# A change to a kernel

A Trainium2 kernel in raw Bass. Each change is traced through the code before it is run; then its result is given, and at the end why.

## The inputs

The reference program's inputs, by name, type and shape:

~~~text
x: float32 [1, 4096, 512]
ctx_1024: float32 [1, 3202, 512]
g_xattn: float32 [1]
g_ffn: float32 [1]
L0_xattn_w_sim: float32 [1536]
L0_xattn_b_sim: float32 [1]
L0_xattn_W_qv: float32 [2048, 512]
L0_xattn_b_qv: float32 [512]
L0_ffn_w_router: float32 [512, 8]
L0_ffn_b_router: float32 [8]
L0_ffn_w1: float32 [8, 512, 2048]
L0_ffn_b1: float32 [8, 2048]
L0_ffn_w2: float32 [8, 2048, 512]
L0_ffn_b2: float32 [8, 512]
~~~

## The kernel

This version passes the check below. Parts that the changes do not touch are left out, as marked.

~~~python
from contextlib import ExitStack
import concourse.bass as bass
from concourse import mybir
ALU = mybir.AluOpType
ACT = mybir.ActivationFunctionType
F32 = mybir.dt.float32
F16 = mybir.dt.float16
I32 = mybir.dt.int32
U32 = mybir.dt.uint32
AX = mybir.AxisListType
RMAX = bass.bass_isa.ReduceOp.max
P = 128
# ... lines 13 to 15 left out
LN_SCALE = 2.0 ** 10
P_SCALE = 2.0 ** 15
# ... lines 18 to 20 left out
NEVER = -1e30
class Steps:
    def __init__(self, eng, sem, call, per, start=0):
        self.eng, self.sem, self.per, self.n = eng, sem, per, 0
        self.base = call * per + start
    def step(self, instruction):
        instruction.then_inc(self.sem, 1)
        self.n += 1
        assert self.n <= self.per
    def wait(self):
        self.eng.wait_ge(self.sem, self.base + self.n)
    def link(self, instruction):
        self.step(instruction)
        self.wait()
# ... lines 35 to 40 left out
def cutter(arena):
    off = [0]
    def take(shape, dtype, at=None):
        n = 1
        for s in shape:
            n *= s
        words = n * (2 if dtype == F16 else 4) // 4
        a = off[0] if at is None else at
        if at is None:
            off[0] += words
        assert a + words <= arena.shape[1], (a + words, arena.shape)
        v = arena[:, a:a + words]
        if dtype != F32:
            v = v.bitcast(dtype)
        names = "abcdef"[:len(shape)]
        if len(shape) > 1:
            v = v.rearrange(f"p ({' '.join(names)}) -> p {' '.join(names)}",
                            **{names[i]: shape[i] for i in range(1, len(shape))})
        return v
    return take, off
class ExpertWeights:
    CH = 8
    SK = 6
    def __init__(self, nc, st, arena, at, w1, b1, w2):
        def sem(name):
            return st.enter_context(nc.semaphore(name))
        self.w1, self.b1, self.w2 = w1, b1, w2
        self.E, self.D, self.F = E, D, F = w1.shape
        self.KD, self.KF = D // P, F // P
        take, _ = cutter(arena[:, at:])
        self.w1s = take([2, self.KD * F], F16)
        self.w2s = None
        self.raw = take([self.KD * F], F32)
# ... lines 74 to 84 left out
    def load(self, sp, e, second):
        D, F, KF = self.D, self.F, self.KF
# ... lines 87 to 145 left out
class MergeOperands:
    def __init__(self, nc, st, arena, at, NB, w_qv, b_qv, g_x, g_f, w_r, b_r, hc):
        def sem(name):
            return st.enter_context(nc.semaphore(name))
        self.w_qv, self.b_qv, self.g_x, self.g_f, self.w_r, self.b_r, self.hc = w_qv, b_qv, g_x, g_f, w_r, b_r, hc
        self.D = D = w_qv.shape[1]
        self.KD = KD = D // P
        self.FT = FT = 3 * KD
        E = w_r.shape[1]
        take, off = cutter(arena)
# ... lines 156 to 164 left out
        take, _ = cutter(arena[:, at:])
# ... lines 166 to 174 left out
        self.w_loaded = [sem(f"w_loaded_{n}") for n in range(4)]
        self.p_loaded, self.mx_done, self.mx_router, self.mx_all, self.prep, self.w_hi, self.w_lo, self.t_done = (
            sem(s) for s in ("p_loaded", "mx_done", "mx_router", "mx_all", "prep", "w_hi", "w_lo", "t_done"))
        self.f_loaded = [sem("f_loaded_0"), sem("f_loaded_1")]
        self.x_loaded = [sem("x2_loaded_0"), sem("x2_loaded_1")]
        self.y_done = sem("y_done")
    def load_block(self, sp, x, feats, b, v):
        rows = bass.ds(b * 256, 256)
        sp.dma_start(self.ft[v].rearrange("p f s k i -> p (f s k i)"),
                     feats[bass.ds(b, 1)].rearrange("o p f c -> (o p) (f c)")).then_inc(self.f_loaded[v], 16)
        sp.dma_start(self.x2[v], x[rows, :].rearrange("(q p) d -> p q d", p=P)).then_inc(self.x_loaded[v], 16)
    def load_small(self, sp):
        sp.dma_start(self.bqb, self.b_qv.partition_broadcast(P)).then_inc(self.p_loaded, 16)
        sp.dma_start(self.brb, self.b_r.partition_broadcast(P)).then_inc(self.p_loaded, 16)
        sp.dma_start(self.gx, self.g_x.partition_broadcast(P)).then_inc(self.p_loaded, 16)
        sp.dma_start(self.gf, self.g_f.partition_broadcast(P)).then_inc(self.p_loaded, 16)
# ... lines 191 to 196 left out
    def sum_part(self, act, n):
        act.wait_ge(self.w_loaded[n], 16)
        size = self.KD * self.D
        act.activation(self.Wt.rearrange("p c s d -> p (c s d)")[:, 0:size],
                       self.W.rearrange("p c d -> p (c d)")[:, n * size:(n + 1) * size], ACT.Abs,
                       accum_out=self.mx[:, n:n + 1]).then_inc(self.mx_done, 1)
# ... lines 203 to 216 left out
        s.link(dve.scalar_tensor_tensor(out=t1[:, 0:1], in0=mx[:, 3:4], scalar=32.0, in1=mx[:, 0:1],
                                        op0=ALU.mult, op1=ALU.add))
        s.link(dve.tensor_scalar(t1[:, 0:1], t1[:, 0:1], 1 / LN_SCALE, TINY, ALU.mult, ALU.max))
        s.link(dve.scalar_tensor_tensor(out=t1[:, 1:2], in0=mx[:, 2:3], scalar=32.0, in1=mx[:, 1:2],
                                        op0=ALU.mult, op1=ALU.max))
        s.link(dve.scalar_tensor_tensor(out=u, in0=t1[:, 1:2], scalar=cinv, in1=t1[:, 0:1],
                                        op0=ALU.mult, op1=ALU.max))
# ... lines 224 to 235 left out
        s.step(dve.scalar_tensor_tensor(out=wrs[:, :, 1, :], in0=wr, scalar=rsc[:, 0:1], in1=wrs[:, :, 0, :],
                                        op0=ALU.mult, op1=ALU.subtract))
# ... lines 238 to 261 left out
    def merge(self, pe, q, out):
        pe.wait_ge(self.f_loaded[0], 16)
        for k in range(self.FT):
            pe.wait_ge(self.w_lo, k + 1)
            for s, r in ((0, 0), (0, 1), (1, 0)):
                mm = pe.matmul(out[:, q, :], self.ft[0][:, k // self.KD, s, k % self.KD, q * P:(q + 1) * P],
                               self.Wt[:, k, r, :], start=(k + s + r == 0), stop=(k == self.FT - 1 and s == 1))
        mm.then_inc(self.y_done, 1)
    def low(self, dve, k):
        dve.wait_ge(self.w_hi, k + 1)
        dve.scalar_tensor_tensor(out=self.Wt[:, k, 1, :], in0=self.W[:, k, :],
                                 scalar=self.sc3[:, k // self.KD:k // self.KD + 1],
                                 in1=self.Wt[:, k, 0, :], op0=ALU.mult, op1=ALU.subtract).then_inc(self.w_lo, 1)
def attention(nc, ps, arena, cst, x, ctx, w_sim, b_sim, feats, rows, hc_out, mg):
    D = x.shape[1]
    KD = D // P
    NI, J = x.shape[0], ctx.shape[0]
    IB = 256
    NB = NI // IB
    QT = IB // P
    JT = -(-J // P)
    NP = JT // 2
    FT = mg.FT
    JR = J - (JT - 1) * P
    AHEAD = 5
# ... lines 287 to 297 stand in the diff
    at = off[0]
    ctxN = take([JT, 2, D], F16)
    raw = take([JT, D], F32, at)
    prob = take([3, 2, 2, IB], F16)
    M = take([2, IB], F32)
    Mc = take([IB], F32)
    Mb = take([2, IB], F32)
    L = take([2, IB], F32)
# ... lines 306 to 318 stand in the diff
    wq = take([2, KD], F32)
    wmx = take([2], F32)
    bound, qp2, qscale = take([1], F32), take([1], F32), take([1], F32)
# ... lines 322 to 335 stand in the diff
    psS_first = ps[:, 0:2, :]
    psA = ps[:, 2:6, 0:IB]
    psT = [ps[:, 2 + h, :].bitcast(F16).rearrange("p (c i) -> p c i", i=P) for h in range(2)]
    psE = ps[:, 6, :].bitcast(F16).rearrange("p (c i) -> p c i", i=P)
    psL = ps[:, 6, 0:IB]
    psC = ps[:, 7, :]
    with ExitStack() as st:
        def sem(name):
            return st.enter_context(nc.semaphore(name))
        const_loaded, made, tail_zero, tail_loaded, setup = (sem(s) for s in (
            "const_loaded", "made", "tail_zero", "tail_loaded", "setup"))
        GROUPS = 5
        GT = (JT - 1) // GROUPS
        assert GT * GROUPS == JT - 1
        ctx_loaded = [sem(f"ctx_loaded_{g}") for g in range(GROUPS)]
        g_step, g_all, q_all = (sem(s) for s in ("g_step", "g_all", "q_all"))
        c_hi, c_lo, c_kept, ct_done, ct_act, ct_dve = (sem(s) for s in (
            "c_hi", "c_lo", "c_kept", "ct_done", "ct_act", "ct_dve"))
        x_loaded, ln_step, ln_sd, ln_hi, ln_t, et_ready, et_out, q_step, q_hi = (sem(s) for s in (
            "x_loaded", "ln_step", "ln_sd", "ln_hi", "ln_t", "et_ready", "et_out", "q_step", "q_hi"))
        qk_done, scores_ready, max_done, sub_done, exp_done, hi_done, p_ready, slot_free, av_done = (
            sem(s) for s in ("qk_done", "scores_ready", "max_done", "sub_done", "exp_done",
                             "hi_done", "p_ready", "slot_free", "av_done"))
# ... lines 359 to 371 stand in the diff
                sp.dma_start(xs, x[bass.ds(b * IB, IB), :].rearrange("(q p) d -> p q d", p=P))\
                    .then_inc(x_loaded, 16)
            def store_e(b):
                sp.wait_ge(et_ready, QT * b + QT)
                sp.dma_start(feats[bass.ds(b, 1), :, 0, :].rearrange("o p c -> (o p) c"),
                             eT[:, bass.ds(b % 2, 1)].rearrange("p o s k i -> p (o s k i)"))\
                    .then_inc(et_out, 16)
                sp.wait_ge(et_out, 16 * b + 16)
            def store_f(c):
                sp.wait_ge(f_lo, KD * c + KD)
                sp.dma_start(feats[bass.ds(c, 1), :, 1:3, :].rearrange("o p f c -> (o p) (f c)"),
# ... lines 383 to 389 stand in the diff
                             ctx[g * GT * P:(g + 1) * GT * P, :].rearrange("(j p) d -> p j d", p=P))\
                    .then_inc(ctx_loaded[g], 16)
                if g == 0:
                    with nc.allow_non_contiguous_dma("two columns of w_sim, once"):
                        for n in (1, 2):
                            sp.dma_start(wcol[:, n - 1, :], w_sim[n * D:(n + 1) * D].rearrange("(k p) -> p k", p=P))\
# ... lines 396 to 412 stand in the diff
                store_e(b)
                store_f(b - 2)
            store_f(NB - 3)
            store_e(NB - 1)
            sp.wait_ge(qk_done, NP * NB)
            mg.load_weights(sp)
            store_f(NB - 2)
            sp.wait_ge(e_step, EK * NB)
            sp.wait_ge(ln_step, LK * NB)
            sp.wait_ge(ln_t, QT * NB)
            mg.load_block(sp, x, feats, 0, 0)
# ... lines 424 to 443 stand in the diff
            pool.partition_all_reduce(wmx, wmx, P, RMAX).then_inc(q_all, 1)
            pool.wait_ge(g_step, 1)
# ... lines 446 to 448 left out
        def _(dve):
            def norm_stats(b):
                s = Steps(dve, ln_step, b, LK)
                dve.wait_ge(x_loaded, 16 * b + 16)
                for q in range(QT):
                    s.step(dve.bn_stats(stats[:, q, :], xs[:, q, :]))
                s.wait()
# ... lines 456 to 458 left out
            def norm(b):
                s = Steps(dve, ln_step, b, LK)
# ... lines 461 to 463 left out
                for q in range(QT):
                    s.step(dve.tensor_scalar(xs[:, q, :], xs[:, q, :], mv[:, q, 0:1], rs[:, q:q + 1],
                                             ALU.subtract, ALU.mult))
            def norm_lo(b):
                s = Steps(dve, ln_step, b, LK)
                s.n = 3 * QT + 1
# ... lines 470 to 481 stand in the diff
                et = eT[:, bass.ds(b % 2, 1)].rearrange("p o s k i -> p (o s) k i")[:, :, :, q * P:(q + 1) * P]
                dve.wait_ge(et_ready, QT * b + q + 1)
                if q:
                    s.wait()
                s.link(dve.tensor_tensor(es, et[:, 0], et[:, 1], ALU.add))
                for k in range(KD):
                    s.step(dve.tensor_scalar(es[:, k, :], es[:, k, :], wq[:, 1, k:k + 1], wq[:, 0, k:k + 1],
                                             ALU.mult, ALU.add))
            def query_lo(b, q):
                s = Steps(dve, q_step, b, QK)
                s.n = q * (KD + 2) + KD + 1
                dve.wait_ge(q_hi, QT * b + q + 1)
                s.step(dve.tensor_tensor(qT[:, 1, :, q * P:(q + 1) * P], es, qT[:, 0, :, q * P:(q + 1) * P],
# ... lines 495 to 499 left out
            def running_max(b, t):
                n = b * NP + t
                dve.wait_ge(scores_ready, n + 3)
                if t == 0:
                    dve.tensor_copy(M, slot_of(n)).then_inc(max_done, 1)
                else:
                    dve.wait_ge(max_done, n)
                    dve.tensor_tensor(M, M, slot_of(n), ALU.max).then_inc(max_done, 1)
            def slot_of(a):
                return S[:, bass.ds(a % SLOTS, 1)].rearrange("p o h i -> p (o h) i")
            def split_pair(t):
                for h in range(2):
                    j = 2 * t + h
                    dve.wait_ge(c_hi, j + 1)
                    dve.scalar_tensor_tensor(out=ch[:, h, 1, :], in0=raw[:, j, :], scalar=gscale[:, 0:1],
                                             in1=ch[:, h, 0, :], op0=ALU.mult, op1=ALU.subtract)\
                       .then_inc(c_lo, 1)
# ... lines 517 to 529 stand in the diff
                dve.scalar_tensor_tensor(out=pr[:, 1], in0=slot_of(a), scalar=P_SCALE, in1=pr[:, 0],
                                         op0=ALU.mult, op1=ALU.subtract).then_inc(p_ready, 1)
                if first:
                    dve.tensor_copy(L, slot_of(a)).then_inc(slot_free, 1)
                else:
                    dve.wait_ge(slot_free, SLOTS + a)
                    dve.tensor_tensor(L, L, slot_of(a), ALU.add).then_inc(slot_free, 1)
            def fold_sums(c):
                dve.wait_ge(slot_free, SLOTS + NP * (c + 1))
                dve.tensor_tensor(Lh, L[:, 0, :], L[:, 1, :], ALU.add).then_inc(l_ready, 1)
            def merge_maxima(c):
                dve.wait_ge(max_done, NP * (c + 1))
                dve.tensor_tensor(Mc, M[:, 0, :], M[:, 1, :], ALU.max).then_inc(merge_done, 1)
            def maxima(c):
                dve.wait_ge(mT_done, c + 1)
# ... lines 545 to 554 stand in the diff
                s.link(dve.reciprocal(R, psL))
                dve.wait_ge(av_done, NP * (c + 1) + 3)
                for k in range(KD):
                    s.step(dve.scalar_tensor_tensor(out=hq[:, k, :], in0=psA[:, k, :], scalar=1 / P_SCALE,
                                                    in1=R, op0=ALU.mult, op1=ALU.mult))
            def products(c, k):
                dve.wait_ge(acc_step, ACK * (c + 1))
                dve.wait_ge(e_step, EK * (c + 1))
                if k >= 2:
                    dve.wait_ge(f_lo, KD * c + k - 1)
                dve.scalar_tensor_tensor(out=ehs[:, k % 2, :], in0=hq[:, k, :], scalar=1 / LN_SCALE / 32,
# ... lines 566 to 578 left out
            def pool_part(c, k):
# ... lines 580 to 582 left out
                if k:
                    s.wait()
# ... lines 585 to 589 left out
            def pool_update(c):
                s = Steps(dve, hc_step, c, HK)
                s.n = 3
                dve.wait_ge(e_step, EK * (c + 1))
# ... lines 594 to 598 left out
            def iteration(b, first=False, last=False, norms=True):
                dve.wait_ge(mb_ready, b)
                a0 = NP * (b - 1)
                subtract(a0)
# ... lines 603 to 606 left out
                subtract(a0 + 1)
                subtract(a0 + 2)
                if not last:
                    running_max(b, 1)
                low_and_sum(a0, True)
                pool_top(b - 1)
                if not last:
# ... lines 614 to 621 stand in the diff
                        running_max(b, t + AHEAD - 1)
                    if not first and t < KD:
                        products(b - 2, t)
# ... lines 625 to 637 left out
                    if not last:
                        if t == 8:
                            merge_maxima(b)
# ... lines 641 to 646 stand in the diff
                            query_lo(b + 1, (t - 10) // 2)
                    if t + 1 == NP:
# ... lines 649 to 655 left out
                            mg.fold_hc(dve)
            dve.sem_inc(slot_free, SLOTS)
# ... lines 658 to 664 stand in the diff
            norm_stats(0)
            s = Steps(dve, setup, 0, 11)
            s.n = 5
            dve.wait_ge(q_all, 1)
            s.link(dve.scalar_tensor_tensor(out=bound, in0=wmx[:, 1:2], scalar=32.0, in1=wmx[:, 0:1],
                                            op0=ALU.mult, op1=ALU.add))
            s.link(dve.tensor_scalar(bound, bound, TINY, None, ALU.max))
            scale_of(s, qscale, qp2, bound)
# ... lines 673 to 679 stand in the diff
                                  apply_absolute_value=True)
                if g == 0:
                    for q in range(QT):
                        query(0, q)
                        query_lo(0, q)
            dve.wait_ge(tail_loaded, 16)
            dve.tensor_reduce(cmax[:, JT - 1:JT], raw[:, JT - 1, :], AX.X, ALU.max,
                              apply_absolute_value=True).then_inc(setup, 1)
            dve.wait_ge(setup, 12)
            s = Steps(dve, g_step, 0, 6)
            s.step(dve.tensor_reduce(gmax, cmax, AX.X, ALU.max))
# ... lines 691 to 694 left out
            s.link(dve.tensor_scalar(sinv, qp2, cinv_g, 2.0 ** -TOP, ALU.mult, ALU.mult))
            split_pair(0)
            for t in range(NP):
                if t + 1 < NP:
# ... lines 699 to 704 left out
                    norm(1)
                if t == 4:
# ... lines 707 to 712 stand in the diff
            query(1, 1)
            query_lo(1, 1)
# ... lines 715 to 719 left out
            for k in range(FT):
                mg.low(dve, k)
# ... lines 722 to 727 left out
        def _(act):
            def split_pair(t):
                for h in range(2):
                    j = 2 * t + h
                    if t:
                        act.wait_ge(ct_done, j + 1)
                        act.wait_ge(c_kept, j - 1)
                    act.activation(ch[:, h, 0, :], raw[:, j, :], ACT.Identity, bias=zero[:, 0:1],
                                   scale=gscale[:, 0:1]).then_inc(c_hi, 1)
# ... lines 737 to 744 left out
            def norm_hi(b):
                for q in range(QT):
                    act.wait_ge(ln_step, LK * b + 2 * QT + 2 + q)
                    act.copy(eh[:, q, 0, :], xs[:, q, :]).then_inc(ln_hi, 1)
            def norm_turned(b, q, old):
                if old and q == 0:
                    act.wait_ge(et_out, 16 * (b - 1))
                    act.wait_ge(e_step, EK * (b - 1))
                et = eT[:, bass.ds(b % 2, 1)].rearrange("p o s k i -> p (o s k) i")
                act.wait_ge(ln_t, QT * b + q + 1)
                act.copy(et[:, :, q * P:(q + 1) * P], psE).then_inc(et_ready, 1)
            def query_hi(b, q, old):
                if old and q == 0:
                    act.wait_ge(qk_done, NP * b)
                act.wait_ge(q_step, QK * b + (KD + 2) * q + KD + 1)
                act.copy(qT[:, 0, :, q * P:(q + 1) * P], es).then_inc(q_hi, 1)
            def scores(b, t):
                n = b * NP + t
                act.wait_ge(qk_done, n + 1)
                act.wait_ge(slot_free, n + 1)
                slot = S[:, bass.ds(n % SLOTS, 1)].rearrange("p o h i -> p (o h) i")
                bank = psS[:, bass.ds(n % 2, 1)].rearrange("p o h i -> p (o h) i")
                if t < NP - 1:
                    act.activation(slot, bank, ACT.Identity, bias=zero[:, 0:1], scale=sinv[:, 0:1])\
# ... lines 769 to 776 stand in the diff
                act.activation(slot, slot, ACT.Exp).then_inc(exp_done, 1)
                act.wait_ge(av_done, a + 1)
                act.wait_ge(exp_done, a + 1)
                act.activation(prob[:, bass.ds(a % 3, 1), 0].rearrange("p o h i -> p (o h) i"), slot,
                               ACT.Copy, scale=P_SCALE).then_inc(hi_done, 1)
            def high_hq(c, k):
                if k == 0:
                    act.wait_ge(acc_step, ACK * (c + 1))
                    act.wait_ge(f_out, 16 * (c + 1))
                act.copy(feat[:, 0, 0, k, :], hq[:, k, :]).then_inc(f_hi, 1)
            def high_eh(c, k):
                act.wait_ge(f_eh, KD * c + k + 1)
                act.copy(feat[:, 1, 0, k, :], ehs[:, k % 2, :]).then_inc(f_hi, 1)
            def keep_maxima(c):
                act.wait_ge(mb_done, c + 1)
                act.copy(Mb, psC.rearrange("p (n i) -> p n i", n=2)).then_inc(mb_ready, 1)
            def iteration(b, first=False, last=False, norms=True):
                a0 = NP * (b - 1)
# ... lines 795 to 805 left out
                act.wait_ge(hc_step, HK * (b - 1) + 3)
                act.activation(rr, top, ACT.Exp, bias=neg[:, 0:1]).then_inc(hc_w, 1)
                act.activation(wrow, Mb[:, 1, :], ACT.Exp, bias=neg[:, 0:1], accum_out=ws).then_inc(hc_w, 1)
                for t in range(NP):
# ... lines 810 to 823 left out
                    if not last and t + AHEAD < NP:
                        scores(b, t + AHEAD)
                    if not last and t == 12:
                        keep_maxima(b)
# ... lines 828 to 834 stand in the diff
                norm_turned(0, q, False)
            for q in range(QT):
                query_hi(0, q, False)
            act.wait_ge(g_step, 6)
            split_pair(0)
            for t in range(NP):
                if t + 1 < NP:
# ... lines 842 to 867 left out
        def _(pe):
            def turn_e(b, q):
# ... lines 870 to 872 left out
                for s in range(2):
                    for k in range(KD):
# ... lines 875 to 881 stand in the diff
                    for s in range(2):
                        for k in range(KD):
                            mm = pe.transpose(psT[h][:, s * KD + k, :], ch[:, h, s, k * P:(k + 1) * P], ident)
                    mm.then_inc(ct_done, 1)
# ... lines 886 to 908 stand in the diff
                pe.matmul(psL, onesf, Lh, start=True, stop=True).then_inc(lsum_done, 1)
            def turn_maxima(c):
                pe.wait_ge(merge_done, c + 1)
                for q in range(QT):
                    mm = pe.transpose(psC[:, q * P:(q + 1) * P], Mc[:, q * P:(q + 1) * P], identf)
# ... lines 914 to 921 stand in the diff
                    spread_maxima(0)
                if not last:
# ... lines 924 to 928 left out
                    for t in range(1, AHEAD):
                        scores(b, t)
# ... lines 931 to 937 stand in the diff
                        scores(b, t + AHEAD)
                    if norms and t in (5, 7):
# ... lines 940 to 945 left out
            pe.sem_inc(av_done, 3)
            pe.sem_inc(ct_done, 2)
# ... lines 948 to 950 left out
            turn_ctx(0)
            for t in range(NP):
# ... lines 953 to 959 stand in the diff
                if t in (5, 6):
                    turn_e(1, t - 5)
# ... lines 962 to 969 left out
def merge_and_route(nc, ps, arena, cst, x, feats, rows, x1_out, mg, ew):
    D = x.shape[1]
    KD = D // P
    NI = x.shape[0]
    IB = 256
    NB, QT = NI // IB, IB // P
    E = ew.E
    CAP = rows.shape[0] // E
    NS = E * CAP
    FT = mg.FT
    ROW = rows.shape[1]
# ... lines 981 to 983 left out
    take, _ = cutter(arena[:, mg.end:EARLY])
# ... lines 985 to 1013 left out
    with ExitStack() as st:
        def sem(name):
            return st.enter_context(nc.semaphore(name))
        made, start = sem("made2"), sem("start")
        f_loaded, x_loaded = mg.f_loaded, mg.x_loaded
        x_stored = [sem("x1_stored_0"), sem("x1_stored_1")]
        y_done = mg.y_done
        y_step, sd_done, hi_done, turned, xt_ready, logits, e_done, r_step, counted = (sem(s) for s in (
            "y_step", "sd_done", "row_hi", "turned", "xt_ready", "logits", "e_done", "r_step",
            "counted"))
        sent, row_free = [[sem(f"{name}_{v}") for v in range(2)] for name in ("sent", "row_free")]
        sp_passed, dve_passed, pool_passed = (sem(f"{e}_passed_2") for e in ("sp", "dve", "pool"))
# ... lines 1026 to 1050 left out
        def _(pool):
            pool.memset(lneps, LN_EPS / LN_SCALE ** 2).then_inc(made, 1)
            pool.memset(trif, 1.0).then_inc(made, 1)
            pool.iota(tok, pattern=[[P, NI // P]], base=0, channel_multiplier=1).then_inc(made, 1)
            pool.iota(iota8, pattern=[[1, E]], base=0, channel_multiplier=0,
                      allow_small_or_imprecise_dtypes=True).then_inc(made, 1)
            pool.wait_ge(made, 4)
            pool.affine_select(out=trif, in_=trif, compare_op=ALU.is_gt, fill=0.0, base=0,
                               pattern=[[1, P]], channel_multiplier=-1).then_inc(made, 1)
            pool.sem_inc(row_free[0], 1)
            pool.sem_inc(row_free[1], 1)
# ... lines 1062 to 1065 left out
            def send(n):
                for v in range(2):
# ... lines 1068 to 1076 left out
                    pool.sem_inc(row_free[v], 1)
# ... lines 1078 to 1205 left out
        def _(act):
# ... lines 1207 to 1221 left out
            def tail(c):
# ... lines 1223 to 1242 left out
        def _(pe):
            def merge(b, v, q, part, old):
                if old and part == 0:
                    pe.wait_ge(y_step, YK * (b - 2) + 2 * q + 2)
                for k in range(part * FT // 2, (part + 1) * FT // 2):
                    for s, r in ((0, 0), (0, 1), (1, 0)):
                        mm = pe.matmul(psY[v][:, q, :], ft[v][:, k // KD, s, k % KD, q * P:(q + 1) * P], Wt[:, k, r, :],
# ... lines 1250 to 1252 left out
            def turn_rows(c, v):
                for q in range(QT):
                    pe.wait_ge(y_step, YK * c + 5 * QT + 2 + q)
                    for s in range(2):
                        for k in range(KD):
                            mm = pe.transpose(psR[q][:, s * KD + k, :],
                                              halves[v][:, q, s * D + k * P:s * D + (k + 1) * P], ident)
                    mm.then_inc(turned, 1)
            def router(c):
                pe.wait_ge(xt_ready, QT * (c + 1))
                for q in range(QT):
                    for k in range(KD):
                        for s, r in ((0, 0), (0, 1), (1, 0)):
                            mm = pe.matmul(psG[:, q, :], xT[:, q, s, k, :], wrs[:, k, r, :],
# ... lines 1267 to 1291 left out
def experts(nc, ps, arena, cst, ew, b2, rows, out):
    E, D, F, KD, KF, CH, SK = ew.E, ew.D, ew.F, ew.KD, ew.KF, ew.CH, ew.SK
    CAP = rows.shape[0] // E
    ST = CAP // P
    HALF = CAP // 2
    ROW = rows.shape[1]
    NT = out.shape[0]
    take, _ = cutter(arena[:, :EARLY])
# ... lines 1300 to 1316 left out
    with ExitStack() as st:
        def sem(name):
            return st.enter_context(nc.semaphore(name))
# ... lines 1320 to 1425 left out
        def _(act):
# ... lines 1427 to 1430 left out
            def layer_1(e):
                for f in range(KF):
# ... lines 1433 to 1438 left out
                    act.activation(h32[f % 2].rearrange("p (h i) -> p h i", h=2), psH[:, f % 2], ACT.Gelu,
                                   bias=b1T[:, bass.ds(n, 1)], scale=inv1[:, 0:1]).then_inc(g_done, 1)
# ... lines 1441 to 1464 left out
        def _(pe):
            def turn(e, t):
# ... lines 1467 to 1470 left out
                for s in range(2):
                    for k in range(KD):
                        mm = pe.transpose(psX[t % 2][:, s * KD + k, :], Xh[:, t, s * D + k * P:s * D + (k + 1) * P], ident)
                mm.then_inc(x_turned, 1)
            def layer_1(e):
                pe.wait_ge(xt_ready, ST * (e + 1))
                pe.wait_ge(s_lo, CH * (2 * e + 1))
                for f in range(KF):
# ... lines 1479 to 1481 left out
                    for k in range(KD):
                        for s, r in ((0, 0), (0, 1), (1, 0)):
                            for h in range(2):
                                mm = pe.matmul(psH[:, f % 2, h, :], w1s[:, s, k * F + f * P:k * F + (f + 1) * P],
# ... lines 1486 to 1488 left out
            def layer_2(e, more=True):
                pe.wait_ge(s_lo, CH * (2 * e + 2))
                for t in range(ST):
# ... lines 1492 to 1496 left out
                    for f in range(KF):
                        if t == 0:
                            pe.wait_ge(h_lo, e * KF + f + 1)
                        for s, r in ((0, 0), (0, 1), (1, 0)):
                            mm = pe.matmul(psO[:, t % 2, :], hT[:, f, s, t * P:(t + 1) * P],
# ... lines 1502 to 1511 left out
def gated_layer(nc, x, ctx, g_x, g_f, w_sim, b_sim, w_qv, b_qv, w_r, b_r, w1, b1, w2, b2, out):
    x, ctx, out = (a.rearrange("o n d -> (o n) d") for a in (x, ctx, out))
    NI, D = x.shape
    E = w_r.shape[1]
    CAP = max(1, int(1.25 * NI / E))
    ROW = D + 4
    with ExitStack() as st:
# ... lines 1519 to 1525 left out
        ps = st.enter_context(nc.psum_tensor("ps", [P, 8, 512], F32))
        feats = nc.dram_tensor("feats", [NI // 256, P, 3, 2048], F16, kind="Internal").ap()
        rows = nc.dram_tensor("rows", [E * CAP, ROW], F32, kind="Internal").ap()
        mg = MergeOperands(nc, st, arena, SMALL, NI // 256, w_qv, b_qv, g_x, g_f, w_r, b_r, hc)
        attention(nc, ps, arena[:, :SMALL], cst, x, ctx, w_sim, b_sim, feats, rows, hc, mg)
        ew = ExpertWeights(nc, st, arena, EARLY, w1, b1, w2)
# ... lines 1532 to 1549 left out
~~~

## The check

Each version is built for the chip and then run in the instruction-level simulator with its race detector on. The run must end, and the outputs must be finite and agree with the reference within bounds. A version can fail by a data race, a semaphore race, a deadlock, NaN or inf, wrong values, a read of memory that it has not written, or a refusal by the build. The simulator fills memory that was never written with NaN and refuses most reads of bytes that still belong to an earlier tile.

## Change 1, to the kernel above

~~~diff
--- before.py
+++ after.py
@@ -287,11 +287,12 @@
     SLOTS = NP + AHEAD
     assert JT == 2 * NP
     take, off = cutter(arena)
-    ctxT = take([2, KD, JT * P], F16)
+    ctxT = take([2, KD, (JT - 1) * P], F16)
     qT = take([2, KD, IB], F16)
     eT = take([2, 2, KD, IB], F16)
     xs = take([QT, D], F32)
     eh = take([QT, 2, D], F16)
+    es = take([KD, P], F32)
     assert off[0] == mg.scores
     S = take([SLOTS, 2, IB], F32)
     assert off[0] >= mg.end
@@ -306,13 +307,17 @@
     Lh = Mc
     R = take([IB], F32)
     wrow = take([IB], F32)
-    dg = take([2, QT, P], F32)
-    es = take([KD, P], F32)
+    tailw = take([2, D], F32)
+    tails, tailT = take([2, QT, JR], F32), take([QT, P], F32)
+    tailc = take([JR], F32)
     ehs = take([2, IB], F32)
     at = off[0]
     hq = take([KD, IB], F32)
     ch = take([2, 2, D], F16, at)
+    blank = take([rows.shape[1]], F32, off[0] + 1024)
+    tails_in = take([2, D], F32, off[0])
     feat = take([2, 2, KD, IB], F16)
+    w23b = take([2, D], F32, off[0])
     e32 = take([KD, IB], F32)
     w1b = take([D], F32)
     wcol = take([2, KD], F32)
@@ -322,14 +327,13 @@
     ew, ewt = take([NI // P], F32), take([QT], F32)
     cmax = take([JT], F32)
     gmax, gp2, gscale, sinv = (take([1], F32) for _ in range(4))
-    pad, zero = take([1], F32), take([1], F32)
+    zero = take([1], F32)
     bs = take([1], F32)
     stats, mv, sd, rs = take([QT, 6], F32), take([QT, 2], F32), take([QT], F32), take([QT], F32)
     m2 = take([2, QT], F32)
     top, new, neg, rr, ws = (take([1], F32) for _ in range(5))
     hcp = take([KD], F32)
     lneps = take([1], F32)
-    blank = take([rows.shape[1]], F32)
     ident, identf, onesf = cst["ident"], cst["identf"], cst["onesf"]
     hc, wtot, cinv_g = hc_out["hc"], hc_out["wtot"], hc_out["ctx_inv"]
     psS = ps[:, 0:2, :].rearrange("p s (h i) -> p s h i", h=2)
@@ -359,13 +363,16 @@
         merge_done, mT_done, dg_step, mb_done, mb_ready, lsum_done, acc_step = (sem(s) for s in (
             "merge_done", "mT_done", "dg_step", "mb_done", "mb_ready", "lsum_done", "acc_step"))
         rows_blank, l_ready = sem("rows_blank"), sem("l_ready")
+        tail_rows, tail_done, tail_step, tailT_ready = (sem(s) for s in (
+            "tail_rows", "tail_done", "tail_step", "tailT_ready"))
         f_hi, f_eh, f_lo, f_out = (sem(s) for s in ("f_hi", "f_eh", "f_lo", "f_out"))
         hc_step, hc_w, e_step = (sem(s) for s in ("hc_step", "hc_w", "e_step"))
         sp_passed, dve_passed = sem("sp_passed"), sem("dve_passed")
         block = st.enter_context(nc.Block())
         LK = 5 * QT + 2
         QK = QT * (KD + 2)
-        ACK, HK, EK, DK = KD + 1, 5, 2 * KD, 2 * QT + 2
+        ACK, HK, EK, DK = KD + 1, 5, 2 * KD, 2
+        COPIES = (0, 32, 64)
         @block.sync
         def _(sp):
             def load_x(b):
@@ -383,7 +390,6 @@
                              feat.rearrange("p f s k i -> p (f s k i)")).then_inc(f_out, 16)
                 sp.wait_ge(f_out, 16 * c + 32)
                 apart(sp, sp_passed)
-            sp.sem_inc(f_out, 16)
             load_x(0)
             for g in range(GROUPS):
                 sp.dma_start(raw[:, g * GT:(g + 1) * GT, :],
@@ -396,17 +402,23 @@
                                 .then_inc(const_loaded, 16)
                     sp.dma_start(w1b, w_sim[0:D].partition_broadcast(P)).then_inc(const_loaded, 16)
                     sp.dma_start(bs, b_sim.partition_broadcast(P)).then_inc(const_loaded, 16)
+                    sp.dma_start(w23b, w_sim[D:3 * D].rearrange("(n d) -> n d", n=2).partition_broadcast(P))\
+                        .then_inc(tail_rows, 16)
+                    sp.dma_start(tails_in, ctx[(JT - 1) * P:J, :].partition_broadcast(P)).then_inc(tail_rows, 16)
             mg.load_small(sp)
             sp.wait_ge(tail_zero, 1)
-            sp.dma_start(raw[0:JR, JT - 1, :], ctx[(JT - 1) * P:J, :]).then_inc(tail_loaded, 16)
+            for r in COPIES:
+                sp.dma_start(raw[r:r + JR, JT - 1, :], ctx[(JT - 1) * P:J, :]).then_inc(tail_loaded, 16)
             for b in range(2):
                 sp.wait_ge(ln_step, LK * (b + 1))
                 load_x(b + 1)
                 store_e(b)
                 if b == 0:
-                    sp.wait_ge(made, 9)
+                    sp.wait_ge(made, 8)
                     sp.dma_start(rows.rearrange("(t p) c -> p t c", p=P), bcast(blank, rows.shape[0] // P))\
                         .then_inc(rows_blank, 16)
+            sp.wait_ge(rows_blank, 16)
+            sp.sem_inc(f_out, 16)
             with sp.Fori(2, NB - 1) as b:
                 sp.wait_ge(ln_step, LK * (b + 1))
                 load_x(b + 1)
@@ -424,20 +436,18 @@
             sp.wait_ge(slot_free, SLOTS + NP * NB)
             mg.load_block(sp, x, feats, 1, 1)
             store_f(NB - 1)
-            sp.wait_ge(rows_blank, 16)
         @block.gpsimd
         def _(pool):
             pool.memset(raw[:, JT - 1, :], 0.0).then_inc(tail_zero, 1)
             pool.memset(onesf, 1.0).then_inc(made, 1)
             pool.memset(identf, 0.0).then_inc(made, 1)
-            pool.memset(pad, NEVER).then_inc(made, 1)
+            pool.memset(tailT, NEVER).then_inc(made, 1)
             pool.memset(zero, 0.0).then_inc(made, 1)
             pool.memset(lneps, LN_EPS / LN_SCALE ** 2).then_inc(made, 1)
             pool.memset(blank, 0.0).then_inc(made, 1)
             pool.wait_ge(made, 6)
             pool.iota(blank[:, D:D + 1].bitcast(U32), pattern=[[0, 1]], base=NI, channel_multiplier=0)\
                 .then_inc(made, 1)
-            pool.memset(pad[0:JR, :], 0.0).then_inc(made, 1)
             pool.affine_select(out=identf, in_=identf, compare_op=ALU.not_equal, fill=1.0, base=0,
                                pattern=[[-1, P]], channel_multiplier=1).then_inc(made, 1)
             pool.wait_ge(setup, 5)
@@ -470,12 +480,39 @@
                 for q in range(QT):
                     dve.wait_ge(ln_hi, QT * b + q + 1)
                     s.step(dve.tensor_tensor(eh[:, q, 1, :], xs[:, q, :], eh[:, q, 0, :], ALU.subtract))
+                tail_scores(b)
                 for q in range(QT):
                     s.step(dve.tensor_tensor_reduce(out=xs[:, q, :], in0=xs[:, q, :], in1=w1b,
                                                     scale=1 / LN_SCALE, scalar=bs[:, 0:1], op0=ALU.mult,
                                                     op1=ALU.add, accum_out=ewt[:, q:q + 1]))
                 s.wait()
                 s.step(dve.tensor_copy(ew[:, bass.ds(b * QT, QT)], ewt))
+            def tail_weights():
+                dve.wait_ge(tail_rows, 32)
+                s = Steps(dve, tail_done, 0, 2 * JR)
+                for j in range(JR):
+                    s.link(dve.tensor_tensor(tailw[:, j, :], tails_in[:, j, :], w23b[:, 1, :], ALU.mult))
+                    s.link(dve.tensor_tensor_reduce(out=tails_in[:, j, :], in0=tails_in[:, j, :], in1=w23b[:, 0, :],
+                                                    scale=1.0, scalar=0.0, op0=ALU.mult, op1=ALU.add,
+                                                    accum_out=tailc[:, j:j + 1]))
+            def tail_scores(b):
+                s = Steps(dve, tail_step, b, QT * JR + 1)
+                for q in range(QT):
+                    for j in range(JR):
+                        if q or j:
+                            s.wait()
+                        s.step(dve.tensor_tensor_reduce(out=es.rearrange("p k i -> p (k i)"), in0=xs[:, q, :],
+                                                        in1=tailw[:, j, :], scale=1 / LN_SCALE,
+                                                        scalar=tailc[:, j:j + 1], op0=ALU.mult, op1=ALU.add,
+                                                        accum_out=tails[:, bass.ds(b % 2, 1), q, j:j + 1]
+                                                        .rearrange("p o j -> p (o j)")))
+            def tail_columns(b):
+                s = Steps(dve, tail_step, b, QT * JR + 1)
+                s.n = QT * JR
+                s.wait()
+                t = tails[:, bass.ds(b % 2, 1)].rearrange("p o q j -> p (o q) j")
+                to = tailT.rearrange("p q (r c) -> p q r c", c=32)[:, :, 0:len(COPIES), 0:JR]
+                s.step(dve.tensor_copy(to, t[:, :, None, :].broadcast_to([P, QT, len(COPIES), JR])))
             def query(b, q):
                 s = Steps(dve, q_step, b, QK)
                 s.n = q * (KD + 2)
@@ -517,13 +554,31 @@
                 for h in range(2):
                     j = 2 * t + h
                     dve.wait_ge(c_lo, j + 1)
-                    dve.tensor_copy(ctxN[:, j], ch[:, h]).then_inc(c_kept, 1)
+                    if j < JT - 1:
+                        dve.tensor_copy(ctxN[:, j], ch[:, h]).then_inc(c_kept, 1)
+                if t == NP - 1:
+                    dve.tensor_copy(ctxN[:, JT - 1, 0, :], ch[:, 1, 0, :]).then_inc(c_kept, 1)
+                    dve.wait_ge(c_kept, JT)
+                    dve.tensor_copy(ctxN[COPIES[1]:COPIES[1] + JR, JT - 1, 0, :],
+                                    ch[COPIES[1]:COPIES[1] + JR, 1, 1, :]).then_inc(c_kept, 1)
+                    return
                 dve.wait_ge(ct_done, 2 * t + 4)
                 dve.tensor_copy(ctxT[:, :, :, (2 * t + 1) * P:(2 * t + 2) * P],
                                 psT[1].rearrange("p (s k) i -> p s k i", s=2)).then_inc(ct_dve, 1)
             def subtract(a):
                 dve.tensor_tensor(slot_of(a), slot_of(a), bcast(Mb[:, 0, :], 2), ALU.subtract)\
                    .then_inc(sub_done, 1)
+            def low_and_sum_last(a):
+                dve.wait_ge(hi_done, a + 1)
+                pr = prob[:, bass.ds(a % 3, 1)].rearrange("p o s h i -> p (o s) h i")
+                slot, low = slot_of(a), slice(COPIES[2], COPIES[2] + JR)
+                dve.scalar_tensor_tensor(out=pr[:, 1, 0, :], in0=slot[:, 0, :], scalar=P_SCALE, in1=pr[:, 0, 0, :],
+                                         op0=ALU.mult, op1=ALU.subtract)
+                dve.scalar_tensor_tensor(out=pr[low, 0, 1, :], in0=slot[low, 1, :], scalar=P_SCALE,
+                                         in1=pr[low, 0, 1, :], op0=ALU.mult, op1=ALU.subtract).then_inc(p_ready, 1)
+                dve.wait_ge(slot_free, SLOTS + a)
+                dve.tensor_tensor(L[:, 0, :], L[:, 0, :], slot[:, 0, :], ALU.add)
+                dve.tensor_tensor(L[0:JR, 1, :], L[0:JR, 1, :], slot[0:JR, 1, :], ALU.add).then_inc(slot_free, 1)
             def low_and_sum(a, first):
                 dve.wait_ge(hi_done, a + 1)
                 pr = prob[:, bass.ds(a % 3, 1)].rearrange("p o s h i -> p (o s) h i")
@@ -545,10 +600,7 @@
                 s = Steps(dve, dg_step, c, DK)
                 s.link(dve.tensor_reduce(m2[:, 0, :], psC[:, 0:IB].rearrange("p (q i) -> p q i", q=QT),
                                          AX.X, ALU.max))
-                s.link(dve.tensor_tensor(m2[:, 1, :], m2[:, 0, :], ew[:, bass.ds(c * QT, QT)], ALU.add))
-                for n in range(2):
-                    for q in range(QT):
-                        s.step(dve.tensor_scalar(dg[:, n, q, :], identf, m2[:, n, q:q + 1], None, ALU.mult))
+                s.step(dve.tensor_tensor(m2[:, 1, :], m2[:, 0, :], ew[:, bass.ds(c * QT, QT)], ALU.add))
             def take_acc(c):
                 s = Steps(dve, acc_step, c, ACK)
                 dve.wait_ge(lsum_done, c + 1)
@@ -614,8 +666,10 @@
                     for t in range(2, AHEAD):
                         running_max(b, t)
                 for t in range(NP):
-                    if t + 1 < NP:
+                    if t + 2 < NP:
                         low_and_sum(a0 + t + 1, False)
+                    elif t + 2 == NP:
+                        low_and_sum_last(a0 + t + 1)
                     if t + 3 < NP:
                         subtract(a0 + t + 3)
                     if not last and 0 < t <= NP - AHEAD:
@@ -641,6 +695,9 @@
                         if t == 10:
                             maxima(b)
                     if norms:
+                        if t == 9:
+                            dve.wait_ge(qk_done, NP * (b + 1))
+                            tail_columns(b + 1)
                         if t in (8, 11):
                             query(b + 1, (t - 8) // 3)
                         if t in (10, 12):
@@ -658,7 +715,7 @@
             dve.memset(top, NEVER).then_inc(setup, 1)
             dve.memset(hc, 0.0).then_inc(setup, 1)
             dve.memset(wtot, 0.0).then_inc(setup, 1)
-            dve.wait_ge(made, 9)
+            dve.wait_ge(made, 8)
             dve.tensor_copy(ident, identf).then_inc(setup, 1)
             dve.wait_ge(const_loaded, 64)
             dve.tensor_reduce(wmx, wcol, AX.X, ALU.max, apply_absolute_value=True).then_inc(setup, 1)
@@ -673,7 +730,9 @@
             s.step(dve.tensor_scalar(wq[:, 0, :], wcol[:, 0, :], qscale[:, 0:1], None, ALU.mult))
             s.link(dve.tensor_scalar(wq[:, 1, :], wcol[:, 1, :], qscale[:, 0:1], 1 / LN_SCALE, ALU.mult, ALU.mult))
             norm(0)
+            tail_weights()
             norm_lo(0)
+            tail_columns(0)
             for g in range(GROUPS):
                 dve.wait_ge(ctx_loaded[g], 16)
                 dve.tensor_reduce(cmax[:, g * GT:(g + 1) * GT], raw[:, g * GT:(g + 1) * GT, :], AX.X, ALU.max,
@@ -707,6 +766,7 @@
                     norm_lo(1)
             query(1, 0)
             running_max(0, NP - 1)
+            tail_columns(1)
             merge_maxima(0)
             query_lo(1, 0)
             maxima(0)
@@ -769,8 +829,7 @@
                        .then_inc(scores_ready, 1)
                 else:
                     act.activation(slot[:, 0, :], bank[:, 0, :], ACT.Identity, bias=zero[:, 0:1], scale=sinv[:, 0:1])
-                    act.activation(slot[:, 1, :], bank[:, 1, :], ACT.Identity, bias=pad[:, 0:1], scale=sinv[:, 0:1])\
-                       .then_inc(scores_ready, 1)
+                    act.copy(slot[:, 1, :], bank[:, 1, :]).then_inc(scores_ready, 1)
             def probabilities(a):
                 slot = S[:, bass.ds(a % SLOTS, 1)].rearrange("p o h i -> p (o h) i")
                 act.wait_ge(sub_done, a + 1)
@@ -828,7 +887,7 @@
                     if last and 4 <= t < 8:
                         mg.sum_part(act, t - 4)
             act.sem_inc(scores_ready, 2)
-            act.wait_ge(made, 9)
+            act.wait_ge(made, 8)
             norm_sd(0)
             norm_hi(0)
             for q in range(QT):
@@ -875,7 +934,7 @@
                         mm = pe.transpose(psE[:, s * KD + k, :], eh[:, q, s, k * P:(k + 1) * P], ident)
                 mm.then_inc(ln_t, 1)
             def turn_ctx(t):
-                for h in range(2):
+                for h in range(2 if t < NP - 1 else 1):
                     pe.wait_ge(c_lo, 2 * t + h + 1)
                     if t:
                         pe.wait_ge((ct_act, ct_dve)[h], t)
@@ -886,23 +945,29 @@
             def scores(b, t):
                 n = b * NP + t
                 pe.wait_ge(scores_ready, n + 1)
-                for h in range(2):
+                for h in range(2 if t < NP - 1 else 1):
                     out = psS[:, bass.ds(n % 2, 1), h, :].rearrange("p o i -> p (o i)")
                     for k in range(KD):
                         for s, r in ((0, 0), (0, 1), (1, 0)):
                             mm = pe.matmul(out, ctxT[:, s, k, (2 * t + h) * P:(2 * t + h + 1) * P], qT[:, r, k, :],
                                            start=(k == 0 and s + r == 0), stop=(k == KD - 1 and s == 1))
+                if t == NP - 1:
+                    pe.wait_ge(tail_step, (QT * JR + 1) * (b + 1))
+                    out = psS[:, bass.ds(n % 2, 1), 1, :].rearrange("p o i -> p (o i)")
+                    for q in range(QT):
+                        mm = pe.transpose(out[:, q * P:(q + 1) * P], tailT[:, q, :], identf)
                 mm.then_inc(qk_done, 1)
             def products(b, t):
                 a = (b - 1) * NP + t
                 pe.wait_ge(p_ready, a + 1)
                 for h in range(2):
+                    tail = t == NP - 1 and h == 1
                     for k in range(KD):
-                        for s, r in ((0, 0), (0, 1), (1, 0)):
+                        for s, r in ((0, 0),) if tail else ((0, 0), (0, 1), (1, 0)):
                             mm = pe.matmul(
                                 psA[:, k, :], ctxN[:, 2 * t + h, s, k * P:(k + 1) * P],
                                 prob[:, bass.ds(a % 3, 1), r, h, :].rearrange("p o i -> p (o i)"),
-                                start=(t + h + s + r == 0), stop=(t == NP - 1 and h == 1 and s == 1))
+                                start=(t + h + s + r == 0), stop=tail)
                 mm.then_inc(av_done, 1)
             def sums(c):
                 pe.wait_ge(l_ready, c + 1)
@@ -914,8 +979,11 @@
                 mm.then_inc(mT_done, 1)
             def spread_maxima(c):
                 pe.wait_ge(dg_step, DK * (c + 1))
-                pe.matmul(psC, onesf, dg.rearrange("p n q i -> p (n q i)"), start=True, stop=True)\
-                  .then_inc(mb_done, 1)
+                for n in range(2):
+                    for q in range(QT):
+                        mm = pe.matmul(psC[:, (n * QT + q) * P:(n * QT + q + 1) * P],
+                                       m2[:, n, q:q + 1].broadcast_to([P, P]), identf, start=True, stop=True)
+                mm.then_inc(mb_done, 1)
             def iteration(b, first=False, last=False, norms=True):
                 if first:
                     turn_maxima(0)
@@ -931,7 +999,7 @@
                 if not first:
                     pe.wait_ge(acc_step, ACK * (b - 1))
                 if first:
-                    pe.wait_ge(c_kept, JT)
+                    pe.wait_ge(c_kept, JT + 1)
                 for t in range(NP):
                     products(b, t)
                     if not last and t + AHEAD < NP:
@@ -953,7 +1021,8 @@
                 if t + 1 < NP:
                     turn_ctx(t + 1)
                 pe.wait_ge(ct_act, t + 1)
-                pe.wait_ge(ct_dve, t + 1)
+                if t + 1 < NP:
+                    pe.wait_ge(ct_dve, t + 1)
                 if t == 0:
                     pe.wait_ge(q_step, QK)
                 scores(0, t)
~~~

### Trace

1. The diff, hunk by hunk.
- Layout: `ctxT` loses one 128-column tile; `es` moves before `S`. `dg` and `pad` go; `tailw`, `tails`, `tailT`, `tailc` arrive; `tails_in` and `blank` alias `feat`; `w23b` aliases `e32`.
- Semaphores: four `tail_*` added; `DK` becomes 2; `COPIES = (0, 32, 64)`.
- SP: `f_out` pre-increment moves behind `rows_blank`; two broadcast loads on `tail_rows`; the tail load becomes three DMAs on `tail_loaded`; `made` 9 becomes 8.
- Pool: `pad` memsets go, a `tailT` memset arrives.
- DVE: `tail_weights`, `tail_scores`, `tail_columns`, the last branch of the context split, `low_and_sum_last`, and a shorter `maxima`.
- ACT: the last score half becomes a copy.
- PE: last tile not turned, `tailT` transposed instead, one product for the tail, four small matmuls in `spread_maxima`, `c_kept` wait JT + 1.

2. Layout. `feats` rows of 2048 equal 2·KD·IB with IB = 256, so KD = 4 and D = 512. `ctxT` shrinks by 2·4·128 fp16 = 512 words, and `es` is 4·128 = 512 words, so `assert off[0] == mg.scores` keeps its value. `feat` is 2·2·4·256 fp16 = 2048 words: `tails_in` covers 0 to 1023, `blank` covers 1024 to 1539 (D + 4 = 516). `w23b` needs 1024 words and `e32` has 4·256 = 1024. The two-row buffers require JR = 2.

3. Is `blank` overwritten in `feat` before its DMA has read it? The first `feat` write, `high_hq(0, 0)`, has `act.wait_ge(f_out, 16 * (c + 1))`, that is 16. SP raises `f_out` only after `sp.wait_ge(rows_blank, 16)`. That wait covers the read; `tails_in` is consumed far earlier, in setup.

4. `made`: six memsets, one iota and one affine select give 8. DVE, ACT and SP all wait 8. The count agrees.

5. `tail_rows`: two DMAs of 16, and `dve.wait_ge(tail_rows, 32)` takes the full total. `tail_weights` therefore reads landed bytes whichever DMA ends first.

6. `tail_loaded`: does the reader's wait follow the new count? The writer is now
`for r in COPIES:` / `sp.dma_start(raw[r:r + JR, JT - 1, :], ...).then_inc(tail_loaded, 16)`.
Trips: rows 0–1, rows 32–33, rows 64–65, for a total of 48. SP waits `tail_zero` once before the loop and nothing between the three. The reader, before and after, is `dve.wait_ge(tail_loaded, 16)` followed by `dve.tensor_reduce(cmax[:, JT - 1:JT], raw[:, JT - 1, :], ...)` on all partitions. To check that no hunk touches it: the hunk at old 673 ends at offset 59 (739 − 680), and the next hunk is old 707 to new 766, also 59. Nothing changes between them, so the wait stays at 16.

7. What can meet 16? The first DMA alone, the second alone, the third alone, or a mix of partial increments. The Trainium skill's DMA page says that completion is not FIFO per issuing engine, and that two DMAs in flight on one semaphore can fill each other's counts. On HWDGE it adds that the sequencer immediately writes the increments of engines a DMA does not use; with an outer dim of 2 here, k is at most 2, so a first DMA may give at least 14 at once and three together at least 42, before any data lands. The wait at 16 can thus pass with none of the rows there.

8. Does another line order the loads before the read? DVE waits beforehand on `ctx_loaded[g]`, which are earlier and separate DMAs, and on `made`, `const_loaded`, `q_all`, `tail_rows`; none follows the tail DMAs. SP later stores and loads, but DVE's reduction does not wait on those. `dve.wait_ge(setup, 12)` comes after the reduction. ACT's `split_pair` reads `raw[:, JT-1, :]` behind `g_step`, which is itself behind the same weak wait. Nothing printed waits for 32 or 48. The read of rows 0–1, 32–33 and 64–65 is also unordered with at least two of the writes.

9. Context split. At t = NP − 1, h = 0 raises `c_kept` to JT − 1, the copy of `ch[:, 1, 0, :]` to JT, and the copy of rows 32–33 of the low part to JT + 1. DVE waits JT between the overlapping copies and PE waits JT + 1. No turn of the last tile is awaited on `ct_dve`, because PE guards it with `if t + 1 < NP`. These counts hold.

10. Tail scores. Each block takes QT·JR + 1 = 5 steps: four reductions, then the column copy. PE waits 5 for block 0, which `tail_columns(0)` supplies in setup. In the loop `dve.wait_ge(qk_done, NP * (b + 1))` at t = 9 protects `tailT`; PE issues the last `scores(b, ...)` at its t = NP − 6. That needs `p_ready` from DVE trips before it. For NP = 13 (the t == 12 branches require at least 13), PE's t = 7 needs DVE's t = 6, so no cycle appears there.

11. Values. Rows 0–1 give hi·hi, rows 32–33 hi·lo, rows 64–65 lo·hi; the other rows hold `NEVER` and become 0 after Exp, and `L` adds rows 0 to JR only. In `spread_maxima` a broadcast `m2` column against `identf` gives m2[j] on every partition; each `start=True` clears bits but not data, and no group stays open in that bank. Slices start at 0, 32 and 64 with matching quadrants.

12. Weighing. The one fault is the unchanged wait of 16 against three concurrent increments of 16 on `tail_loaded`. It is structural, present on every schedule. The ambiguous wait comes before the unordered read of `raw`, so the forecast is a semaphore race reported there; the data race on the same bytes is the close alternative.

Verdict before the run: it fails with a semaphore race (chance of passing: 4 in 100).

### Result

The version failed with a semaphore race.

~~~text
SemaphoreRace: DVE (I-290) waits for semaphore $120 tail_loaded >= 16, which can be met by SP (I-70) (incremented it to 16) and also by SP (I-72) (incremented it to 48): on hardware the wait may pass after either.
~~~

## Trying a fix

Steps 6 to 8 already found this fault: the message's `tail_loaded >= 16` is the DVE wait before the reduction into `cmax[:, JT - 1:JT]`, and SP's increments to 16 and to 48 are two of the three `COPIES` loads. The wait has to cover all three, hence 48.

~~~diff
--- before.py
+++ after.py
@@ -742,5 +742,5 @@
                         query(0, q)
                         query_lo(0, q)
-            dve.wait_ge(tail_loaded, 16)
+            dve.wait_ge(tail_loaded, 16 * len(COPIES))
             dve.tensor_reduce(cmax[:, JT - 1:JT], raw[:, JT - 1, :], AX.X, ALU.max,
                               apply_absolute_value=True).then_inc(setup, 1)
~~~

Three loads of 16 give exactly 48, and no other increment of `tail_loaded` is printed, so the wait passes only once all rows have landed. The loads write disjoint rows behind `tail_zero`, and ACT reads them behind `g_step`, which follows this wait. The risk left is a second fault that the race hid, in the `tailT` handshake, the aliases over `feat` and `e32`, or the narrower last tile; the counts traced for them hold. Chance of passing: 66 in 100.

The patched version passed the check.

The run confirms that a wait for the full 48 removes the race and that no other fault shows behind it in the simulator; the patched version was not run on a chip. The patch cures the fault and orders nothing beyond what the reduction needs. It keeps the three loads in flight together and gives up no part of the change. `tail_rows` already waits for its total of 32.

## Why change 1 failed

A wait on a semaphore shared by DMAs in flight together has to ask for the sum of their increments. The Trainium skill's DMA page gives the ground: they can fill each other's counts. Before the change one load was alone on the semaphore. On a chip the result could be wrong (not run): the wait can pass before the rows land, so `cmax` can be taken over stale rows.

The trace in hindsight. The forecast was right: it named both the fault and its report as a semaphore race. Steps 6 and 7 decided it and hold.

Step 2 does not need the definition of `mg.scores`, which is left out, because the offset at the assert does not change. Step 3 takes `high_hq(0, 0)` as the first `feat` write. That rests partly on left-out lines: the calls of `high_hq` and `high_eh`, and the writes of the low halves, are not printed. The data race of step 8 stands behind the same wait, and the patched version closes it too. The passing run also shows that, in the simulator, the `c_kept`, `tail_step` and tail row counts of steps 9 to 11 left no deadlock or wrong value. The same holds for the parity index of `tails` and the `pe.transpose` of `tailT`, which the patched version keeps.

To carry over. When one DMA is split into several on the same semaphore with no wait between them, check that every reader's wait is raised to the sum of all their increments.
